# A change to a kernel

A Trainium2 kernel in raw Bass. Each change is traced through the code before it is run; then its result is given, and at the end why.

## The inputs

From the reference program:

~~~python
kernel_name = 'mk_gnn_ffn_d2_gnn_r8_006e86'
~~~

The reference program's inputs, by name, type and shape:

~~~text
x: float32 [1250, 512]
src: int32 [21250]
dst: int32 [21250]
edge_attr_128: float32 [21250, 128]
L0_gnn_Wk: float32 [512, 256]
L0_gnn_bk: float32 [256]
L0_gnn_Wq: float32 [512, 256]
L0_gnn_bq: float32 [256]
L0_gnn_Wv: float32 [512, 256]
L0_gnn_bv: float32 [256]
L0_gnn_Wa: float32 [256, 512]
L0_gnn_ba: float32 [512]
L0_gnn_Wf: float32 [512, 512]
L0_gnn_bf: float32 [512]
L0_ffn_router_w: float32 [64, 512]
L0_ffn_bias: float32 [64]
L0_ffn_shared_w_gate: float32 [2, 256, 512]
L0_ffn_shared_w_up: float32 [2, 256, 512]
L0_ffn_shared_w_down: float32 [2, 512, 256]
L0_ffn_w_gate: float32 [64, 256, 512]
L0_ffn_w_up: float32 [64, 256, 512]
L0_ffn_w_down: float32 [64, 512, 256]
L1_gnn_W1: float32 [512, 640]
L1_gnn_b1: float32 [512]
L1_gnn_W2: float32 [512, 512]
L1_gnn_b2: float32 [512]
L1_gnn_W_ih: float32 [1536, 512]
L1_gnn_W_hh: float32 [1536, 512]
L1_gnn_b_ih: float32 [1536]
L1_gnn_b_hh: float32 [1536]
L1_gnn_gamma: float32 [512]
L1_gnn_beta: float32 [512]
L1_gnn_run_mean: float32 [512]
L1_gnn_run_var: float32 [512]
L1_ffn_grid: float32 [12]
L1_ffn_w1_base: float32 [256, 512]
L1_ffn_w1_spline: float32 [256, 512, 8]
L1_ffn_w2_base: float32 [512, 256]
L1_ffn_w2_spline: float32 [512, 256, 8]
~~~

## The kernel

This version passes the check below. Parts that the changes do not touch are left out, as marked.

~~~python
from contextlib import ExitStack
import concourse.bass as bass
from concourse import mybir
ALU = mybir.AluOpType
ACT = mybir.ActivationFunctionType
AX_X = mybir.AxisListType.X
F32 = mybir.dt.float32
F32R = mybir.dt.float32r
F16 = mybir.dt.float16
I32 = mybir.dt.int32
U32 = mybir.dt.uint32
RMAX = bass.bass_isa.ReduceOp.max
P = 128
N = 1250
D = 512
KD = D // P
NB = 10
B = N // NB
E = 21250
T = E // B
TU = 4
U = -(-T // TU)
W = 125
ED = 128
H, DH = 8, 32
HV = H * DH
NE, TOPK = 64, 6
# ... lines 28 to 35 left out
SPANS = [(0, 512), (512, 512), (1024, N - 1024)]
# ... lines 37 to 46 left out
class Core:
    def __init__(self, nc, ctx):
        self.nc, self.sems, self.loads = nc, [], []
        sb = lambda name, shape, dt: ctx.enter_context(nc.sbuf_tensor(name, shape, dt))
        self.xT = sb("xT", [P, KD, N], F32)
        self.nT = sb("nT", [P, KD, N], F32)
        self.par = sb("par", [P, NPAR], F32)
        self.ident = sb("ident", [P, P], F32)
        self.meanw = sb("meanw", [P, P], F32)
        self.iota16 = sb("iota16", [B, N + W + 1], F16)
        self.zero16 = sb("zero16", [1, 512], F16)
        self.eps = sb("eps", [P, 1], F32)
# ... lines 59 to 68 left out
        self.ps = ctx.enter_context(nc.psum_tensor("ps", [P, 8, 512], F32))
        self.psf = self.ps[:, :, :].rearrange("p b c -> p (b c)")
    def sem(self, name):
        self.sems.append(self.nc.alloc_semaphore(name=name))
        return self.sems[-1]
# ... lines 74 to 77 left out
    def ahead(self, stack, name, shape, source):
        buf = stack.enter_context(self.nc.sbuf_tensor(name, shape, F32))
        self.loads.append((buf, source, self.sem(name + "_in")))
# ... lines 81 to 84 left out
def block_range(c, eng, b):
    lo = eng.value_load(c.tab[0:1, b:b + 1], min_val=0, max_val=U - 1)
    hi = eng.value_load(c.tab[0:1, NB + b:NB + b + 1], min_val=1, max_val=U)
    off = eng.value_load(c.tab[0:1, 2 * NB + b:2 * NB + b + 1], min_val=0, max_val=U * NB + U)
    return lo, hi, off
# ... lines 90 to 92 left out
    before = eng.value_load(c.utab[0:1, 2 * U + u:2 * U + u + 1], min_val=0, max_val=U * NB)
# ... lines 94 to 96 left out
def setup(c, d):
    nc = c.nc
    s_const, s_fill, s_pad = (c.sem("su_" + n) for n in ("const", "fill", "pad"))
    c.s_idx, c.s_x = c.sem("su_idx"), c.sem("su_x")
    with nc.Block() as block:
        @block.sync
        def _(sp):
            sp.dma_start(c.dstI[:, :], d["dst"]).then_inc(c.s_idx, 16)
            sp.wait_ge(s_pad, 1)
            sp.dma_start(c.srcI[:, 0:T], d["src"]).then_inc(c.s_idx, 16)
            sp.dma_start(c.xT[:, :, :], d["xT"]).then_inc(c.s_x, 16)
            sp.dma_start(c.par[:, :], d["par"]).then_inc(c.s_x, 16)
        @block.gpsimd
        def _(pool):
            pool.memset(c.srcI[:, :], 0).then_inc(s_pad, 1)
            pool.memset(c.ident[:, :], 0.0).then_inc(s_fill, 1)
            pool.memset(c.zero16[:, :], 0.0)
            pool.memset(c.meanw[:, :], 1.0 / D)
            pool.memset(c.eps[:, :], 1e-5)
            pool.memset(c.one[:, :], 1.0)
            pool.iota(c.iota16[:, :], pattern=[[1, N + W + 1]], base=0, channel_multiplier=0,
                      allow_small_or_imprecise_dtypes=True)
            pool.wait_ge(s_fill, 1)
            pool.affine_select(out=c.ident[:, :], in_=c.ident[:, :], compare_op=ALU.not_equal, fill=1.0,
                               base=0, pattern=[[-1, P]], channel_multiplier=1).then_inc(s_const, 1)
            pool.wait_ge(s_const, 1)
def unit_ranges(c, room):
    at = [0]
    def cut(parts, *shape):
        size = 1
        for n in shape:
# ... lines 128 to 130 left out
        return t if len(shape) == 1 else t.rearrange("p (a b) -> p a b", a=shape[0])
    both = cut(P, 2, U * TU)
    most = cut(P, 2, U * TU)
    thr = cut(1, NB, U)
    tile_no = cut(1, NB, U)
    hi_u = cut(1, 2, U)
    c1 = cut(1, NB, U)
    c2 = cut(1, NB, U)
    lo, hi, cnt, tabf = cut(1, NB), cut(1, NB), cut(1, NB), cut(1, 3 * NB)
    ublo, ubhi, ucnt, uone, upre = (cut(1, U) for _ in range(5))
    s_both, s_most, s_step, s_iota = (c.sem("ur_" + n) for n in ("both", "most", "step", "iota"))
# ... lines 142 to 145 left out
                  allow_small_or_imprecise_dtypes=True).then_inc(s_iota, 1)
        pool.wait_ge(s_both, 2)
        pool.partition_all_reduce(most[:, :, :], both[:, :, :], P, RMAX).then_inc(s_most, 1)
    def dve_part(dve):
        done = [0]
        def then(ins):
            done[0] += 1
            ins.then_inc(s_step, 1)
            dve.wait_ge(s_step, done[0])
        dve.memset(c.dstF[:, :], -1.0)
        dve.memset(c.srcF[:, :], -1.0)
        dve.memset(c.dstN[:, :], 1.0)
        then(dve.memset(both[:, :, :], -1e6))
        dve.wait_ge(c.s_idx, 32)
        then(dve.tensor_copy(c.dstF[:, 0:T], c.dstI[:, :]))
        dve.tensor_copy(c.srcF[:, 0:T], c.srcI[:, 0:T])
        dve.tensor_scalar(c.dstN[:, 0:T], c.dstF[:, 0:T], -1.0, None, ALU.mult)
        dve.tensor_copy(both[0:B, 0, 0:T], c.dstF[:, 0:T]).then_inc(s_both, 1)
        dve.tensor_scalar(both[0:B, 1, 0:T], c.dstF[:, 0:T], -1.0, None, ALU.mult).then_inc(s_both, 1)
        dve.wait_ge(s_most, 1)
        dve.wait_ge(s_iota, 1)
        then(dve.tensor_reduce(hi_u[:, :, :], most[0:1, :, :].rearrange("p a (u q) -> p a u q", q=TU),
                               AX_X, ALU.max))
        up = hi_u[0:1, 0:1, :].broadcast_to([1, NB, U])
        dn = hi_u[0:1, 1:2, :].broadcast_to([1, NB, U])
        then(dve.tensor_tensor(c1[:, :, :], up, thr[:, :, :], ALU.is_ge))
        then(dve.scalar_tensor_tensor(c2[:, :, :], dn, float(B - 1), thr[:, :, :], ALU.add, ALU.add))
        then(dve.scalar_tensor_tensor(c2[:, :, :], c2[:, :, :], 0.0, c1[:, :, :], ALU.is_ge, ALU.mult))
        then(dve.scalar_tensor_tensor(c1[:, :, :], tile_no[:, :, :], -1000.0, c2[:, :, :],
                                      ALU.add, ALU.mult))
        then(dve.tensor_reduce(lo[:, :], c1[:, :, :], AX_X, ALU.min))
        then(dve.tensor_scalar(lo[:, :], lo[:, :], 1000.0, float(U - 1), ALU.add, ALU.min))
        then(dve.scalar_tensor_tensor(c1[:, :, :], tile_no[:, :, :], 1.0, c2[:, :, :], ALU.add, ALU.mult))
        then(dve.tensor_reduce(hi[:, :], c1[:, :, :], AX_X, ALU.max))
        then(dve.scalar_tensor_tensor(hi[:, :], lo[:, :], 1.0, hi[:, :], ALU.add, ALU.max))
        then(dve.tensor_tensor(cnt[:, :], hi[:, :], lo[:, :], ALU.subtract))
        then(dve.memset(tabf[:, 2 * NB:2 * NB + 1], float(U)))
        for b in range(1, NB):
            a = 2 * NB + b
            then(dve.tensor_tensor(tabf[:, a:a + 1], tabf[:, a - 1:a], cnt[:, b - 1:b], ALU.add))
        then(dve.tensor_tensor(tabf[:, 2 * NB:], tabf[:, 2 * NB:], lo[:, :], ALU.subtract))
        then(dve.tensor_copy(tabf[:, 0:NB], lo[:, :]))
        then(dve.tensor_copy(tabf[:, NB:2 * NB], hi[:, :]))
        then(dve.tensor_copy(c.tab[:, :], tabf[:, :]))
        top, low = hi_u[0:1, 0, :], hi_u[0:1, 1, :]
        then(dve.tensor_scalar(ublo[:, :], low, -1.0, None, ALU.mult))
        then(dve.tensor_tensor(ubhi[:, :], top, ublo[:, :], ALU.subtract))
        reach = ubhi[:, :].rearrange("p (o u) -> p o u", o=1).broadcast_to([1, NB, U])
        then(dve.tensor_tensor(c1[:, :, :], reach, thr[:, :, :], ALU.is_ge))
        then(dve.tensor_reduce(ucnt[:, :], c1[:, :, :].rearrange("p b u -> p u b"), AX_X, ALU.add))
        then(dve.memset(uone[:, :], 1.0))
        then(dve.tensor_tensor_scan(upre[:, :], uone[:, :], ucnt[:, :], 0.0, ALU.mult, ALU.add))
        then(dve.tensor_tensor(upre[:, :], upre[:, :], ucnt[:, :], ALU.subtract))
        dve.tensor_copy(c.utab[:, 0:U], ublo[:, :])
        dve.tensor_copy(c.utab[:, U:2 * U], ucnt[:, :])
        then(dve.tensor_copy(c.utab[:, 2 * U:], upre[:, :]))
# ... lines 202 to 253 stand in the diff
        for k in range(kt):
            mm = pe.matmul(c.psf[:, at + a:at + a + w], weight(k, m), source(k)[:, a:a + w],
                           start=(k == 0), stop=(k == kt - 1))
    return mm
def tile_sum(c, bank, rows=P):
    return c.psf[0:rows, bank * 512:bank * 512 + N]
def attention(c, d):
    nc = c.nc
    with ExitStack() as ctx:
        sb = lambda name, shape, dt: ctx.enter_context(nc.sbuf_tensor(name, shape, dt))
        acc = sb("acc", [P, KD, N], F32)
        aggT, den = acc[:, 0:2, :], acc[:, 2:4, :]
        mid = ctx.enter_context(ExitStack())
        sm = lambda name, shape, dt: mid.enter_context(nc.sbuf_tensor(name, shape, dt))
        vs = sm("vs", [B, NB, H, 2 * DH], F32)
        count = sm("count", [B, NB, N], F32)
        by_head = lambda t: t.rearrange("p (h d) -> p h d", d=DH)
        all_k = lambda t, w: t.rearrange("p (o n) -> p o n", o=1).broadcast_to([P, KD, w])
        PIECES = [("qk", i, j) for i in range(len(SPANS)) for j in range(4)] + [("v", b, 0) for b in range(NB)]
        QK = 4 * len(SPANS)
        sizes = (8, 2, 2, 2, 2, 2, 1, 1, 1, 1)
        GROUPS = [range(sum(sizes[:b]), sum(sizes[:b + 1])) for b in range(NB)]
        FIRST, ROT, HL = 3, 5, 4
        bank = lambda r: FIRST + r % ROT
        with ExitStack() as cx:
            sf = lambda name, shape, dt: cx.enter_context(nc.sbuf_tensor(name, shape, dt))
            wqkv = sf("wqkv", [P, 3, KD, HV], F32)
            rstd = sf("rstd0", [P, N], F32)
            hl = sf("qkhl", [P, HL, 2, 512], F32R)
            dst1 = sf("dst1", [B, TU, B], F16)
            src1 = sf("src1", [B, TU, N], F16)
            s_wqkv, s_mean, s_cent, s_sq, s_var, s_std, s_rstd, s_norm, s_mm, s_hi, s_ev, s_tab, s_hot, s_free, \
                s_full, s_out = (c.sem("fr_" + n) for n in ("wqkv", "mean", "cent", "sq", "var", "std", "rstd", "norm",
                                                            "mm", "hi", "ev", "tab", "hot", "free", "full", "out"))
            s_st = [c.sem(f"fr_st{i}") for i in range(HL)]
            pool_ranges, dve_ranges = unit_ranges(c, acc[:, :, :].rearrange("p k n -> p (k n)"))
            mean, var = c.psf[:, 0:N], c.psf[:, 1536:1536 + N]
            block = cx.enter_context(nc.Block())
            @block.gpsimd
            def _(pool):
                pool_ranges(pool)
                pool.memset(vs[:, :, :, DH:], 1.0)
            @block.sync
            def _(sp):
                sp.dma_start(wqkv[:, :, :, :], d["wqkv"]).then_inc(s_wqkv, 16)
                for r in range(QK):
                    _, i, j = PIECES[r]
                    a, w = SPANS[i]
                    sp.wait_ge(s_ev, r + 1)
                    for part in range(2):
                        sp.dma_start(d["qk"][j // 2, part, j % 2 * P:j % 2 * P + P, a:a + w],
                                     hl[:, r % HL, part, 0:w].bitcast(F32)).then_inc(s_st[r % HL], 16)
                for i in range(HL):
                    sp.wait_ge(s_st[i], 32 * len(range(i, QK, HL)))
            @block.tensor
            def _(pe):
                pe.sem_inc(s_free, 2 + 2 * U)
                def piece(r):
# ... lines 312 to 314 left out
                    if kind == "qk":
                        a, w = SPANS[i]
                        pe.wait_ge(s_norm, i + 1)
                        for k in range(KD):
                            mm = pe.matmul(c.ps[:, bank(r), 0:w], wqkv[:, j // 2, k, j % 2 * P:j % 2 * P + P],
                                           c.nT[:, k, a:a + w], start=(k == 0), stop=(k == KD - 1))
                    else:
                        for k in range(KD):
                            mm = pe.matmul(c.ps[0:B, bank(r), 0:HV], c.nT[:, k, i * B:i * B + B], wqkv[:, 2, k, :],
# ... lines 324 to 326 left out
                for a, w in SPANS:
                    for k in range(KD):
                        mm = pe.matmul(mean[:, a:a + w], c.meanw[:, :], c.xT[:, k, a:a + w],
                                       start=(k == 0), stop=(k == KD - 1))
                    mm.then_inc(s_mean, 1)
                for i, (a, w) in enumerate(SPANS):
                    pe.wait_ge(s_sq, i + 1)
                    for k in range(KD):
                        mm = pe.matmul(var[:, a:a + w], c.meanw[:, :], acc[:, k, a:a + w],
                                       start=(k == 0), stop=(k == KD - 1))
                    mm.then_inc(s_var, 1)
                pe.wait_ge(s_wqkv, 16)
                pe.wait_ge(s_std, len(SPANS))
                for b in range(NB):
# ... lines 341 to 346 left out
                    lo, hi, off = block_range(c, pe, b)
                    for a, w in SPANS:
                        pe.matmul(c.psf[0:B, a:a + w], c.zero16[0:1, 0:B], c.zero16[0:1, 0:w],
                                  start=True, stop=False, skip_group_check=True)
                    with pe.Fori(lo, hi) as u:
                        for h in range(TU // 2):
                            pe.wait_ge(s_hot, (u + off) * 2 + h + 1)
                            for q in (2 * h, 2 * h + 1):
                                for a, w in SPANS:
                                    mm = pe.matmul(c.psf[0:B, a:a + w], dst1[:, q, :],
                                                   src1[:, q, a:a + w], start=False, stop=False,
                                                   skip_group_check=True)
                            mm.then_inc(s_free, 1)
                    for a, w in SPANS:
                        mm = pe.matmul(c.psf[0:B, a:a + w], c.zero16[0:1, 0:B], c.zero16[0:1, 0:w],
                                       start=False, stop=True, skip_group_check=True)
                    mm.then_inc(s_full, 1)
            @block.scalar
            def _(act):
                def high(r):
                    kind, i, j = PIECES[r]
                    if kind == "qk":
                        w = SPANS[i][1]
# ... lines 370 to 372 left out
                        act.activation(hl[:, r % HL, 0, 0:w], c.ps[:, bank(r), 0:w], ACT.Identity,
                                       bias=c.p("bq" if j < 2 else "bk", j % 2)).then_inc(s_hi, 1)
                for i, (a, w) in enumerate(SPANS):
                    act.wait_ge(s_cent, i + 1)
                    act.activation(acc[:, :, a:a + w], c.nT[:, :, a:a + w], ACT.Square).then_inc(s_sq, 1)
                for i, (a, w) in enumerate(SPANS):
                    act.wait_ge(s_var, i + 1)
                    act.activation(rstd[:, a:a + w], var[:, a:a + w], ACT.Sqrt, bias=c.eps[:, 0:1])\
                        .then_inc(s_std, 1)
# ... lines 382 to 388 left out
            def _(dve):
# ... lines 390 to 392 left out
                def evict(r):
                    kind, i, j = PIECES[r]
                    if kind == "qk":
                        w = SPANS[i][1]
                        dve.wait_ge(s_hi, r + 1)
                        dve.scalar_tensor_tensor(hl[:, r % HL, 1, 0:w], c.ps[:, bank(r), 0:w],
# ... lines 399 to 401 left out
                    else:
                        dve.wait_ge(s_mm, r + 1)
                        dve.tensor_tensor(vs[:, i, :, 0:DH], by_head(c.ps[0:B, bank(r), 0:HV]),
                                          by_head(c.p("bv", rows=B)), ALU.add).then_inc(s_ev, 1)
                for i, (a, w) in enumerate(SPANS):
                    dve.wait_ge(s_mean, i + 1)
                    dve.tensor_tensor(c.nT[:, :, a:a + w], c.xT[:, :, a:a + w], all_k(mean[:, a:a + w], w),
                                      ALU.subtract).then_inc(s_cent, 1)
                for i, (a, w) in enumerate(SPANS):
                    dve.wait_ge(s_std, i + 1)
                    dve.reciprocal(rstd[:, a:a + w], rstd[:, a:a + w]).then_inc(s_rstd, 1)
                    dve.wait_ge(s_rstd, i + 1)
                    dve.tensor_tensor(c.nT[:, :, a:a + w], c.nT[:, :, a:a + w], all_k(rstd[:, a:a + w], w), ALU.mult)\
                        .then_inc(s_norm, 1)
                for r in GROUPS[0]:
                    evict(r)
                for b in range(NB):
                    lo, hi, off = block_range(c, dve, b)
# ... lines 420 to 437 left out
        s_sc, s_ex, s_wt, s_av, s_raw, s_res = (c.sem("at_" + n) for n in ("sc", "ex", "wt", "av", "raw", "res"))
        s_stk = [c.sem(f"at_stk{i}") for i in range(4)]
        s_out = [c.sem(f"at_out{i}") for i in range(2)]
        scale = DH ** -0.5
# ... lines 442 to 450 left out
        with nc.Block() as block:
            @block.gpsimd
            def _(pool):
                for k in range(KD):
                    pool.tensor_tensor(c.xT[:, k, :], c.xT[:, k, :], c.nT[:, k, :], ALU.add).then_inc(s_res, 1)
            @block.sync
            def _(sp):
                def stack(head):
                    y = head % 4
                    for g in range(P // DH):
                        for to, which, part in ((qs, 0, g // 2), (ks, 1, g % 2)):
                            sp.dma_start(to[g * DH:g * DH + DH, y, :].bitcast(F32),
                                         d["qk"][which, part, head * DH:head * DH + DH, :]).then_inc(s_stk[y], 16)
# ... lines 464 to 482 left out
            def _(pe):
# ... lines 484 to 502 left out
                def values(t):
# ... lines 504 to 507 left out
                    for a, w in SPANS:
                        for y in range(2):
                            mm = pe.matmul(c.psf[y * 2 * DH:y * 2 * DH + 2 * DH, a:a + w], vs[:, b, 2 * pair + y, :],
                                           pair_weights(t)[:, y, a:a + w], start=(b == 0), stop=(b == NB - 1),
                                           skip_group_check=True)
# ... lines 513 to 520 left out
            def _(act):
                def take(pair):
# ... lines 523 to 525 left out
                    act.activation(raw[:, pair % 2, :], c.psf[:, 0:N], ACT.Copy).then_inc(s_raw, 1)
                for t in range(STEPS):
# ... lines 528 to 531 left out
                    for i, part in enumerate(PARTS):
                        act.wait_ge(s_sc, 3 * t + i + 1)
                        at, to = pair_scores(part), pair_weights(t)
                        if part == "rests":
                            ins = act.activation(to[:, :, MAIN:], at.rearrange("p (y n) -> p y n", y=2), ACT.Exp,
                                                 scale=scale)
# ... lines 538 to 544 left out
            def _(dve):
                for t in range(STEPS):
                    for y in range(2):
                        dve.wait_ge(s_ex, 3 * t + y + 2)
                        to = pair_weights(t)[:, y, :]
                        dve.tensor_tensor(to, to, count[:, t % NB, :], ALU.mult)\
                            .then_inc(s_wt, 1)
# ... lines 552 to 555 left out
        s_w, s_d, s_r, s_m1, s_m2, s_a1, s_a2 = (
            c.sem("ao_" + n) for n in ("w", "d", "r", "m1", "m2", "a1", "a2"))
        with nc.Block() as block:
            @block.sync
            def _(sp):
                sp.dma_start(waf[:, :, :], d["waf"]).then_inc(s_w, 16)
            @block.tensor
            def _(pe):
                pe.wait_ge(s_w, 16)
                for i, (a, w) in enumerate(SPANS):
                    for bank, first, kt, source, ready, full in ((0, 0, 2, aggT, 2 * (i + 1), s_m1),
                                                                 (KD, 2, KD, o1, KD * (i + 1), s_m2)):
                        pe.wait_ge(s_r if bank == 0 else s_a1, ready)
                        for m in range(KD):
                            if i and bank:
                                pe.wait_ge(s_a2, KD * (i - 1) + m + 1)
                            for k in range(kt):
                                mm = pe.matmul(c.ps[:, bank + m, 0:w], waf[:, first + k, m * P:m * P + P],
                                               source[:, k, a:a + w], start=(k == 0), stop=(k == kt - 1))
                            mm.then_inc(full, 1)
            @block.vector
            def _(dve):
                for i, (a, w) in enumerate(SPANS):
                    for k in range(2):
                        n, dn, ag = 2 * i + k, den[:, k, a:a + w], aggT[:, k, a:a + w]
                        dve.scalar_tensor_tensor(dn, dn, 0.0, dn, ALU.is_equal, ALU.add).then_inc(s_d, 1)
                        dve.wait_ge(s_d, 2 * n + 1)
                        dve.reciprocal(dn, dn).then_inc(s_d, 1)
                        dve.wait_ge(s_d, 2 * n + 2)
                        dve.scalar_tensor_tensor(ag, ag, 0.0, dn, ALU.max, ALU.mult).then_inc(s_r, 1)
                for i, (a, w) in enumerate(SPANS):
                    dve.wait_ge(s_a2, KD * (i + 1))
                    dve.tensor_tensor(c.xT[:, :, a:a + w], c.xT[:, :, a:a + w], o2[:, :, a:a + w], ALU.add)
            @block.scalar
            def _(act):
                for i, (a, w) in enumerate(SPANS):
                    for bank, to, bias, full, done in ((0, o1, "ba", s_m1, s_a1), (KD, o2, "bf", s_m2, s_a2)):
                        for m in range(KD):
                            act.wait_ge(full, KD * i + m + 1)
                            act.activation(to[:, m, a:a + w], c.ps[:, bank + m, 0:w], ACT.Relu, bias=c.p(bias, m))\
                                .then_inc(done, 1)
def routing(c, d, wexp, s_rgu, s_rdn, ahead):
    nc = c.nc
    with ExitStack() as ctx:
        sb = lambda name, shape, dt: ctx.enter_context(nc.sbuf_tensor(name, shape, dt))
# ... lines 601 to 621 left out
        before = sb("before", [B, B], F16)
        ones16 = sb("ones16", [B, B], F16)
        zero = sb("zero", [P, 2 * D], F32)
        s_lg, s_t, s_te, s_gu, s_sg, s_h, s_rank, s_dn, s_x, s_ex0, s_ex, s_mask, s_step, s_entry, \
            s_const, s_zero, s_init, s_scat, s_fill = (c.sem("ro_" + n) for n in (
                "lg", "t", "te", "gu", "sg", "h", "rank", "dn", "x", "ex0", "ex", "mask", "step",
                "entry", "const", "zero", "init", "scat", "fill"))
        s_rs = [c.sem(f"ro_rs{i}") for i in range(RS)]
        with nc.Block() as block:
            @block.sync
            def _(sp):
                sp.wait_ge(s_zero, 1)
                sp.dma_start(d["slots"].rearrange("(p r) t -> p (r t)", p=P), zero[:, 0:(CH + 1) * 2])\
                    .then_inc(s_init, 16)
                sp.dma_start(d["yrows"][DUMP:DUMP + 1, :], zero[0:1, 0:D]).then_inc(s_init, 16)
                for b in range(NB):
                    sp.wait_ge(s_te, b + 1)
                    sp.dma_start(d["nrows"][b * B:b * B + B, :], rows[:, b % RS, :]).then_inc(s_rs[b % RS], 16)
                for q in range(2):
                    sp.dma_start(wexp[:, q, 0:WGU], d["wexp"][q, :, 0:WGU]).then_inc(s_rgu[q], 16)
                    sp.dma_start(wexp[:, q, WGU:], d["wexp"][q, :, WGU:]).then_inc(s_rdn[q], 16)
                for i in range(RS):
                    sp.wait_ge(s_rs[i], 16 * len(range(i, NB, RS)))
                sp.wait_ge(s_init, 32)
            @block.gpsimd
            def _(pool):
                pool.memset(zero[:, :], 0.0).then_inc(s_zero, 1)
                pool.memset(ones16[:, :], 1.0).then_inc(s_fill, 1)
                pool.iota(ecol[:, :, :], pattern=[[0, NB], [2, NE]], base=0, channel_multiplier=0,
                          allow_small_or_imprecise_dtypes=True)
                pool.iota(tok[:, :], pattern=[[B, NB]], base=0, channel_multiplier=1,
                          allow_small_or_imprecise_dtypes=True)
                pool.wait_ge(s_fill, 1)
                pool.affine_select(out=before[:, :], in_=ones16[:, :], compare_op=ALU.is_gt, fill=0.0,
                                   base=0, pattern=[[1, B]], channel_multiplier=-1).then_inc(s_const, 1)
                pool.wait_ge(s_init, 32)
                for b in range(NB):
                    pool.wait_ge(s_entry, b + 1)
                    for k in range(TOPK):
                        pool.indirect_dma_start(
                            d["slots"], bass.IndirectOffsetOnAxis(ap=c.kidx[:, b, k:k + 1], axis=0),
                            entry[:, b, k, :], None, bounds_check=DUMP - 1, oob_is_err=False).then_inc(s_scat, 16)
                pool.wait_ge(s_scat, 16 * NB * TOPK)
# ... lines 665 to 712 left out
            def _(act):
                act.wait_ge(s_ex0, 1)
                act.activation(ex[:, :, :], ex[:, :, :], ACT.Exp).then_inc(s_ex, 1)
                for b in range(NB):
                    act.wait_ge(s_t, b + 1)
                    if b >= RS:
                        act.wait_ge(s_rs[b % RS], 16 * (b // RS))
                    act.activation(rows[:, b % RS, :], c.ps[0:B, b % 2, :], ACT.Copy).then_inc(s_te, 1)
                for m in range(FS // P):
                    act.wait_ge(s_gu, 2 * m + 1)
                    if m >= 2:
                        act.wait_ge(s_h, m - 1)
                    act.activation(sg[:, m % 2, :], tile_sum(c, 0), ACT.Silu).then_inc(s_sg, 1)
            @block.vector
            def _(dve):
# ... lines 728 to 739 left out
                dve.tensor_tensor(ex[:, :, :], ex[:, :, :], spread(mx[:, :]), ALU.subtract).then_inc(s_ex0, 1)
# ... lines 741 to 757 left out
                def hidden(m):
                    dve.wait_ge(s_gu, 2 * m + 2)
                    dve.wait_ge(s_sg, m + 1)
                    dve.tensor_tensor(hs[:, m, :], sg[:, m % 2, :], tile_sum(c, 3), ALU.mult).then_inc(s_h, 1)
# ... lines 762 to 783 left out
                for m in range(KD):
                    dve.wait_ge(s_dn, m + 1)
                    dve.scalar_tensor_tensor(c.xT[:, m, :], tile_sum(c, m % 2 * 3), 1.0 / SH, c.xT[:, m, :],
                                             ALU.mult, ALU.add).then_inc(s_x, 1)
def experts(c, d, wexp, s_rgu, s_rdn):
    nc = c.nc
    NQ = 4
    with ExitStack() as ctx:
        sb = lambda name, shape, dt: ctx.enter_context(nc.sbuf_tensor(name, shape, dt))
# ... lines 793 to 803 left out
        s_tab, s_idx, s_idn, s_go, s_t, s_xh, s_xl, s_gu, s_sg, s_he, s_hh, s_hl, s_dn, s_y = (
            c.sem("ex_" + n) for n in ("tab", "idx", "idn", "go", "t", "xh", "xl", "gu", "sg", "he", "hh", "hl",
                                       "dn", "y"))
        s_ghi, s_glo, s_dhi, s_dlo = (c.sem("ex_" + n) for n in ("ghi", "glo", "dhi", "dlo"))
        s_g = [c.sem(f"ex_g{i}") for i in range(2)]
        s_st = [c.sem(f"ex_st{i}") for i in range(NQ)]
        ydst = d["yrows"][0:DUMP, :].rearrange("(p e) f -> p e f", p=CH)
        GU, DN = slice(0, WGU), slice(WGU, WEXP)
        with nc.Block() as block:
# ... lines 813 to 839 left out
            def _(pool):
                pool.wait_ge(s_idx, 1)
                with pool.Fori(0, NE // 2) as i:
                    for q in range(2):
                        pool.wait_ge(s_t, i * 2 + q + 1)
                        pool.tensor_copy(idn[:, q, :], idx[:, bass.ds(i * 4 + 2 * q, 2)]).then_inc(s_idn, 1)
                        pool.wait_ge(s_idn, i * 2 + q + 1)
                        pool.sem_inc(s_go, 1)
                        for h in range(2):
                            pool.indirect_dma_start(
                                xg[:, q, h, :], None, d["nrows"],
                                bass.IndirectOffsetOnAxis(ap=idn[:, q, h:h + 1], axis=0)).then_inc(s_g[q], 16)
# ... lines 852 to 911 left out
            def _(act):
                act.wait_ge(s_idx, 2)
                def weights(e, q, part, raw, size, used, to):
# ... lines 915 to 918 left out
                    act.activation(wh[:, s, part], wexp[:, s, part], ACT.Copy).then_inc(to, 1)
# ... lines 920 to 930 left out
                def silu(e, q):
# ... lines 932 to 935 left out
                    act.activation(sg[:, s, :], c.ps[:, 2 + 2 * s, 0:2 * CAP], ACT.Silu).then_inc(s_sg, 1)
# ... lines 937 to 977 left out
            def _(dve):
# ... lines 979 to 990 left out
                def columns(e, q):
# ... lines 992 to 994 left out
                    dve.tensor_tensor(two(xl[:, s, :, :]), c.ps[:, 0:2, 0:2 * CAP], two(xh[:, s, :, :]).bitcast(F32),
                                      ALU.subtract).then_inc(s_xl, 1)
# ... lines 997 to 1031 left out
    PS = 4
    with ExitStack() as ctx:
        part = ctx.enter_context(nc.sbuf_tensor("part", [B, PS, TOPK, D], F32))
        s_p = [c.sem(f"co_p{i}") for i in range(PS)]
        s_sum, s_x = c.sem("co_sum"), c.sem("co_x")
        with nc.Block() as block:
            @block.gpsimd
            def _(pool):
                for b in range(NB):
                    if b >= PS:
                        pool.wait_ge(s_sum, b - PS + 1)
                    for k in range(TOPK):
                        pool.indirect_dma_start(
                            part[:, b % PS, k, :], None, d["yrows"],
                            bass.IndirectOffsetOnAxis(ap=c.kidx[:, b, k:k + 1], axis=0)).then_inc(s_p[b % PS], 16)
            @block.tensor
            def _(pe):
                for b in range(NB):
                    pe.wait_ge(s_p[b % PS], 16 * TOPK * (b // PS + 1))
                    if b >= 2:
                        pe.wait_ge(s_x, b - 1)
                    for m in range(KD):
                        for k in range(TOPK):
                            mm = pe.matmul(c.ps[:, b % 2, m * B:m * B + B], part[:, b % PS, k, m * P:m * P + P],
                                           c.ident[0:B, 0:B], start=(k == 0), stop=(k == TOPK - 1))
                    mm.then_inc(s_sum, 1)
            @block.vector
            def _(dve):
                for b in range(NB):
                    dve.wait_ge(s_sum, b + 1)
                    to = c.xT[:, :, b * B:b * B + B]
                    dve.tensor_tensor(to, to, c.ps[:, b % 2, 0:KD * B].rearrange("p (m n) -> p m n", n=B),
                                      ALU.add).then_inc(s_x, 1)
def feed_forward(c, d):
    nc = c.nc
    with ExitStack() as ctx:
        c.kidx = ctx.enter_context(nc.sbuf_tensor("kidx", [B, NB, TOPK], U32))
        s_rgu, s_rdn = ([c.sem(f"ex_{n}{q}") for q in range(2)] for n in ("rgu", "rdn"))
# ... lines 1070 to 1077 left out
def edge_network(c, d):
    nc = c.nc
    with ExitStack() as ctx:
        sb = lambda name, shape, dt: ctx.enter_context(nc.sbuf_tensor(name, shape, dt))
# ... lines 1082 to 1085 left out
        s_mm, s_add = (c.sem("ed_" + n) for n in ("mm", "add"))
        s_rs = [c.sem(f"ed_rs{i}") for i in range(2)]
        with nc.Block() as block:
            @block.sync
            def _(sp):
                for b in range(NB):
                    sp.wait_ge(s_add, b + 1)
                    sp.dma_start(d["prows"][b * B:b * B + B, :], rows[:, b % 2, :]).then_inc(s_rs[b % 2], 16)
                for i in range(2):
                    sp.wait_ge(s_rs[i], 16 * NB // 2)
            @block.tensor
            def _(pe):
                pe.wait_ge(s_w1a, 16)
                pe.wait_ge(s_w1b, 16)
                for b in range(NB):
                    if b >= 2:
                        pe.wait_ge(s_add, b - 1)
                    for k in range(KD):
                        mm = pe.matmul(c.ps[0:B, b % 2, :], c.nT[:, k, b * B:b * B + B], w1a[:, k, :],
                                       start=(k == 0), stop=(k == KD - 1))
                    mm.then_inc(s_mm, 1)
            @block.vector
            def _(dve):
                spline_constants(c, dve)
                for b in range(NB):
                    dve.wait_ge(s_mm, b + 1)
                    if b >= 2:
                        dve.wait_ge(s_rs[b % 2], 16 * (b // 2))
                    dve.tensor_tensor(rows[:, b % 2, :], c.ps[0:B, b % 2, :], c.p("b1", rows=B), ALU.add)\
                        .then_inc(s_add, 1)
# ... lines 1116 to 1123 left out
        s_edge, s_pre, s_msg, s_dist, s_hot, s_seg, s_add, s_zero, s_wh, s_wl, s_ah, s_al = (
            c.sem("eg_" + n) for n in ("edge", "pre", "msg", "dist", "hot", "seg", "add", "zero", "wh", "wl", "ah", "al"))
        s_a = [c.sem(f"eg_a{i}") for i in range(2)]
        s_g = [c.sem(f"eg_g{i}") for i in range(4)]
# ... lines 1128 to 1131 left out
        with nc.Block() as block:
            @block.sync
            def _(sp):
                for u in range(U):
                    if u >= 2:
                        sp.wait_ge(s_al, u - 1)
                    w = len(tiles_of(u)) * B
                    sp.dma_start(attr[:, u % 2, 0:w], d["attr"][:, u * TU * B:u * TU * B + w]).then_inc(s_a[u % 2], 16)
            @block.gpsimd
            def _(pool):
                pool.memset(c.ST[:, :, :], 0.0).then_inc(s_zero, 1)
                for t in range(T):
                    p = t // 2
                    if t % 2 == 0 and p >= 4:
                        pool.wait_ge(s_pre, p - 3)
                    pool.indirect_dma_start(
                        pg[:, p % 4, t % 2, :], None, d["prows"],
                        bass.IndirectOffsetOnAxis(ap=c.srcI[:, t:t + 1], axis=0)).then_inc(s_g[p % 4], 16)
# ... lines 1150 to 1183 left out
            def _(dve):
                dve.sem_inc(s_add, 1)
                def split(u):
# ... lines 1187 to 1190 left out
                    dve.tensor_tensor(al[:, u % 2, 0:w], attr[:, u % 2, 0:w], ah[:, u % 2, 0:w].bitcast(F32),
                                      ALU.subtract).then_inc(s_al, 1)
# ... lines 1193 to 1200 left out
                def add(u):
                    base, count, n = unit_windows(c, dve, u)
                    with dve.Fori(0, count) as k:
# ... lines 1204 to 1206 left out
                        dve.tensor_tensor(to, to, c.ps[:, ACC, 0:KD * W].rearrange("p (m n) -> p m n", n=W),
                                          ALU.add).then_inc(s_add, 1)
                dve.wait_ge(s_wh, 1)
                dve.tensor_tensor(wl[:, :], w1b[:, :], wh[:, :].bitcast(F32), ALU.subtract).then_inc(s_wl, 1)
# ... lines 1211 to 1222 left out
            def _(act):
# ... lines 1224 to 1233 left out
                for u in range(U):
# ... lines 1235 to 1242 left out
                    with act.Fori(0, count) as k:
                        act.wait_ge(s_hot, n + k + 1)
                        at = window(c, base, k)
                        for q in range(m):
                            ins = act.activation(dist[:, q, :], c.iota16[:, at], ACT.Square,
                                                 bias=c.dstN[:, u * TU + q:u * TU + q + 1])
# ... lines 1249 to 1251 left out
                        act.activation(hot[:, 0:m, :], dist[:, 0:m, :], ACT.Relu, scale=-1.0,
                                       bias=c.one[0:B, 0:1]).then_inc(s_hot, 1)
def cell(c, d, w2, s_w2):
    nc = c.nc
    with ExitStack() as ctx:
        sb = lambda name, shape, dt: ctx.enter_context(nc.sbuf_tensor(name, shape, dt))
# ... lines 1258 to 1270 left out
        s_whh, s_wih, s_ones, s_diag, s_db, s_dbe, s_mm, s_a, s_free, s_step, s_std, s_r, s_n, s_tn, s_t, s_u, \
            s_x, s_bs = (c.sem("ce_" + n) for n in ("whh", "wih", "ones", "diag", "db", "dbe", "mm", "a", "free",
                                                    "step", "std", "r", "n", "tn", "t", "u", "x", "bs"))
        with nc.Block() as block:
            @block.sync
            def _(sp):
                sp.dma_start(whh[:, :, :], d["whh"]).then_inc(s_whh, 16)
                sp.dma_start(wih[:, :, :], d["wih"]).then_inc(s_wih, 16)
            @block.gpsimd
            def _(pool):
                pool.memset(ones[:, :], 1.0).then_inc(s_ones, 1)
# ... lines 1282 to 1318 left out
            def _(act):
                act.activation(sc[:, :], c.p("var"), ACT.Sqrt, bias=c.eps[:, 0:1]).then_inc(s_std, 1)
                act.wait_ge(s_bs, 1)
                for m in range(KD):
# ... lines 1323 to 1331 left out
                    act.activation(rr[:, :], tile_sum(c, 3), ACT.Sigmoid, bias=bs[:, m:m + 1]).then_inc(s_free, 1)
# ... lines 1333 to 1338 left out
                    act.activation(zz[:, m % 2, :], zz[:, m % 2, :], ACT.Identity, scale=sc[:, m:m + 1],
                                   bias=sh[:, m:m + 1]).then_inc(s_u, 1)
            @block.vector
            def _(dve):
# ... lines 1343 to 1347 left out
                for b in range(NB):
# ... lines 1349 to 1352 left out
                    if b >= 1:
                        dve.wait_ge(s_db, b)
                        dve.tensor_copy(degb[:, (b - 1) * B:b * B], c.ps[:, 6 + (b - 1) % 2, 0:B]).then_inc(s_dbe, 1)
                dve.wait_ge(s_db, NB)
                dve.tensor_copy(degb[:, (NB - 1) * B:], c.ps[:, 6 + (NB - 1) % 2, 0:B]).then_inc(s_dbe, 1)
                dve.wait_ge(s_std, 1)
                then(dve.reciprocal(sc[:, :], sc[:, :]))
                then(dve.tensor_tensor(sc[:, :], sc[:, :], c.p("gamma"), ALU.mult))
                then(dve.tensor_tensor(sh[:, :], sc[:, :], c.p("mean"), ALU.mult))
                then(dve.tensor_tensor(sh[:, :], c.p("beta"), sh[:, :], ALU.subtract))
                dve.tensor_tensor(bs[:, :], c.p("bih")[:, 0:8], c.p("bhh")[:, 0:8], ALU.add).then_inc(s_bs, 1)
                dve.wait_ge(s_dbe, NB)
                for m in range(KD):
                    dve.wait_ge(s_mm, m + 1)
                    dve.scalar_tensor_tensor(aT[:, m, :], degb[:, :], c.p("b2", m), tile_sum(c, m % 2 * 3),
                                             ALU.mult, ALU.add).then_inc(s_a, 1)
                for m in range(KD):
# ... lines 1370 to 1372 left out
                    dve.tensor_tensor(v, v, rr[:, :], ALU.mult).then_inc(s_r, 1)
# ... lines 1374 to 1381 left out
                    dve.tensor_tensor(zz[:, m % 2, :], tt[:, :], v, ALU.add).then_inc(s_t, 1)
                    then(dve.tensor_tensor(c.xT[:, m, :], c.xT[:, m, :], c.nT[:, m, :], ALU.add))
                    dve.wait_ge(s_u, m + 1)
                    dve.tensor_tensor(c.xT[:, m, :], c.xT[:, m, :], zz[:, m % 2, :], ALU.add).then_inc(s_x, 1)
# ... lines 1386 to 1392 left out
def spline_constants(c, dve):
    s_step, done = c.sem("kc_step"), [0]
# ... lines 1395 to 1419 left out
def spline_network(c, d):
    nc = c.nc
    with ExitStack() as ctx:
        sb = lambda name, shape, dt: ctx.enter_context(nc.sbuf_tensor(name, shape, dt))
# ... lines 1424 to 1426 left out
        XW, WIDE = KD * B, (KD + KH) * B
# ... lines 1428 to 1432 left out
        sq, ra, rb, lf, rt = (sb("k" + n, [P, 2, WIDE], F32) for n in ("sq", "ra", "rb", "lf", "rt"))
        ft = sb("ft", [P, RF, WIDE], F32)
        src = sb("ksrc", [P, 2, WIDE], F32)
        s_ws1, s_ws1o, s_ws2, s_x, s_sq, s_cube, s_r, s_lf, s_rt, s_ft, s_si, s_mm, s_sum, s_h, s_o = (
            c.sem("kn_" + n) for n in ("ws1", "ws1o", "ws2", "x", "sq", "cube", "r", "lf", "rt", "ft", "si", "mm",
# ... lines 1438 to 1444 left out
        def passes(eng, one, end=NB):
# ... lines 1446 to 1452 left out
        def scale(eng, w, i):
            return eng.tensor_scalar(w[:, :, 1 + i, :], w[:, :, 1 + i, :], kcol(C0, i), None, ALU.mult)
        with nc.Block() as block:
            @block.gpsimd
            def _(pool):
                def inputs(t, y):
                    if not fixed(t) or t >= 2:
                        pool.wait_ge(s_cube, (t - 1) * NKNOT + 2)
                        pool.wait_ge(s_si, t - 1)
                    chunk = slice(t * B, t * B + B) if fixed(t) else bass.ds(t * B, B)
                    pool.tensor_copy(src[:, y, 0:XW].rearrange("p (k n) -> p k n", n=B), c.nT[:, :, chunk])\
                        .then_inc(s_x, 1)
                inputs(0, 0)
                pool.wait_ge(s_w2, 16)
                for i in range(NBAS):
                    scale(pool, w2, i).then_inc(s_ws2, 1)
                def one(t, y):
                    if not fixed(t) or t + 1 < NB:
                        inputs(t + 1, 1 - y)
                passes(pool, one, NB - 2)
            @block.vector
            def _(dve):
# ... lines 1475 to 1478 left out
                for i in range(0, NBAS, 2):
                    scale(dve, w1, i).then_inc(s_ws1, 1)
                def output(t, y):
                    dve.wait_ge(s_sum, t + 1)
                    to = c.xT[:, :, (t - 2) * B:(t - 1) * B] if fixed(t) else c.xT[:, :, bass.ds((t - 2) * B, B)]
                    dve.tensor_tensor(to, to, c.ps[:, 2 + y, 0:KD * B].rearrange("p (m n) -> p m n", n=B),
                                      ALU.add).then_inc(s_o, 1)
                def one(t, y):
# ... lines 1487 to 1492 left out
                    def cubes(j):
                        dve.wait_ge(s_sq, t * NKNOT + j + 1)
                        dve.scalar_tensor_tensor(cube[:, j % RT, cs], x, kcol(NEG, j), sq[:, j % 2, cs],
                                                 ALU.add, ALU.mult).then_inc(s_cube, 1)
                    for j in range(4):
                        cubes(j)
                    for i in range(NBAS):
# ... lines 1500 to 1502 left out
                        dve.scalar_tensor_tensor(lf[:, r, cs], cube[:, i % RT, cs], 0.0, ra[:, r, cs],
                                                 ALU.max, ALU.subtract).then_inc(s_lf, 1)
                        dve.wait_ge(s_r, m * 2 + 2)
                        dve.wait_ge(s_cube, t * NKNOT + i + 5 + 2)
                        dve.scalar_tensor_tensor(rt[:, r, cs], cube[:, (i + 4) % RT, cs], 0.0, rb[:, r, cs],
                                                 ALU.min, ALU.add).then_inc(s_rt, 1)
# ... lines 1509 to 1511 left out
                        dve.scalar_tensor_tensor(ft[:, (1 + i) % RF, cs], rt[:, r, cs], kcol(KAP, i), lf[:, r, cs],
                                                 ALU.mult, ALU.max).then_inc(s_ft, 1)
# ... lines 1514 to 1518 left out
            def _(act):
# ... lines 1520 to 1523 left out
                def one(t, y):
# ... lines 1525 to 1530 left out
                    def square(j):
                        act.wait_ge(s_cube, t * NKNOT + j + 1)
                        act.activation(sq[:, j % 2, cs], x, ACT.Square, bias=kcol(NEG, j)).then_inc(s_sq, 1)
# ... lines 1534 to 1552 left out
            def _(pe):
                pe.sem_inc(s_mm, RF)
                def one(t, y):
# ... lines 1556 to 1566 left out
                    for f in range(NF):
# ... lines 1568 to 1571 left out
                        for w, K, first, M, out in layers:
# ... lines 1573 to 1577 left out
                            for m in range(M):
                                for k in range(K):
                                    a = (first + k) * B
                                    mm = pe.matmul(out[:, m * B:m * B + B], w[:, k, f, m * P:m * P + P],
                                                   ft[:, f % RF, a:a + B], start=False, stop=False,
                                                   skip_group_check=True)
# ... lines 1584 to 1589 left out
def finish(c, d):
    s_out = c.sem("out")
    with c.nc.Block() as block:
        @block.sync
        def _(sp):
            sp.dma_start(d["out"], c.xT[:, :, :]).then_inc(s_out, 16)
            sp.wait_ge(s_out, 16)
# ... lines 1597 to 1608 left out
    a["xT"] = tile(v["x"].T)
# ... lines 1610 to 1648 left out
    for name, shape in (("slots", ((CH + 1) * P, 2)), ("nrows", (N, D)), ("yrows", (DUMP + 1, D)), ("prows", (N, D)),
                        ("qk", (2, 2, HV, N))):
# ... lines 1651 to 1655 left out
~~~

## The check

Each version is built for the chip and then run in the instruction-level simulator with its race detector on. The run must end, and the outputs must be finite and agree with the reference within bounds. A version can fail by a data race, a semaphore race, a deadlock, NaN or inf, wrong values, a read of memory that it has not written, or a refusal by the build. The simulator fills memory that was never written with NaN and refuses most reads of bytes that still belong to an earlier tile.

## Change 1, to the kernel above

~~~diff
--- before.py
+++ after.py
@@ -202,52 +202,108 @@
     return pool_part, dve_part
 def layernorm(c, name):
     nc = c.nc
+    LW, PER = 2 * B, 2
+    LS = N // LW
     with ExitStack() as ctx:
-        sq = ctx.enter_context(nc.sbuf_tensor(name + "sq", [P, KD, N], F32))
-        rstd = ctx.enter_context(nc.sbuf_tensor(name + "rstd", [P, N], F32))
-        s_mean, s_cent, s_sq, s_var, s_std, s_rstd = (
-            c.sem(name + n) for n in ("mean", "cent", "sq", "var", "std", "rstd"))
-        mean, var = c.psf[:, 0:N], c.psf[:, 1536:1536 + N]
-        all_k = lambda t, w: t.rearrange("p (o n) -> p o n", o=1).broadcast_to([P, KD, w])
+        sb = lambda n, shape: ctx.enter_context(nc.sbuf_tensor(name + n, shape, F32))
+        sq = sb("sq", [P, KD, N])
+        part = sb("part", [P, 2, N])
+        rstd = sb("rstd", [B, NB])
+        s_p1, s_p2, s_px, s_mean, s_cent, s_sq, s_var, s_std, s_rstd, s_wide, s_norm = (c.sem(name + n) for n in (
+            "p1", "p2", "px", "mean", "cent", "sq", "var", "std", "rstd", "wide", "norm"))
+        mean, wide = (lambda i: c.ps[:, i % 2, 0:LW]), (lambda i: c.ps[:, 4 + i % 2, 0:LW])
+        var = lambda i: c.ps[0:B, 2 + i % 2, 0:PER]
+        all_k = lambda t: t.rearrange("p (o n) -> p o n", o=1).broadcast_to([P, KD, LW])
+        span = lambda i: slice(i * LW, i * LW + LW)
         loads, c.loads = c.loads, []
         with nc.Block() as block:
             @block.sync
             def _(sp):
                 for buf, source, s in loads:
                     sp.dma_start(buf[(slice(None),) * len(buf.shape)], source).then_inc(s, 16)
+            @block.gpsimd
+            def _(pool):
+                for i in range(LS):
+                    w = span(i)
+                    pool.tensor_tensor(part[:, 0, w], c.xT[:, 0, w], c.xT[:, 1, w], ALU.add).then_inc(s_p1, 1)
+                    pool.tensor_tensor(part[:, 1, w], c.xT[:, 2, w], c.xT[:, 3, w], ALU.add).then_inc(s_p2, 1)
+                    pool.wait_ge(s_p1, i + 1)
+                    pool.wait_ge(s_p2, i + 1)
+                    pool.tensor_tensor(part[:, 0, w], part[:, 0, w], part[:, 1, w], ALU.add).then_inc(s_px, 1)
             @block.tensor
             def _(pe):
-                for a, w in SPANS:
-                    for k in range(KD):
-                        mm = pe.matmul(mean[:, a:a + w], c.meanw[:, :], c.xT[:, k, a:a + w],
-                                       start=(k == 0), stop=(k == KD - 1))
-                    mm.then_inc(s_mean, 1)
-                for i, (a, w) in enumerate(SPANS):
+                def average(i):
+                    pe.wait_ge(s_px, i + 1)
+                    if i >= 2:
+                        pe.wait_ge(s_cent, i - 1)
+                    pe.matmul(mean(i), c.meanw[:, :], part[:, 0, span(i)], start=True, stop=True).then_inc(s_mean, 1)
+                def variance(i):
                     pe.wait_ge(s_sq, i + 1)
-                    for k in range(KD):
-                        mm = pe.matmul(var[:, a:a + w], c.meanw[:, :], sq[:, k, a:a + w],
-                                       start=(k == 0), stop=(k == KD - 1))
+                    if i >= 2:
+                        pe.wait_ge(s_std, i - 1)
+                    for y in range(PER):
+                        b = i * PER + y
+                        for k in range(KD):
+                            mm = pe.matmul(var(i)[:, y:y + 1], sq[:, k, b * B:b * B + B], c.meanw[:, 0:1],
+                                           start=(k == 0), stop=(k == KD - 1), skip_group_check=True)
                     mm.then_inc(s_var, 1)
+                def widen(i):
+                    pe.wait_ge(s_rstd, i + 1)
+                    if i >= 2:
+                        pe.wait_ge(s_norm, i - 1)
+                    for y in range(PER):
+                        b = i * PER + y
+                        mm = pe.matmul(wide(i)[:, y * B:y * B + B], rstd[:, b:b + 1].broadcast_to([B, P]),
+                                       c.ident[0:B, 0:B], start=True, stop=True, skip_group_check=True)
+                    mm.then_inc(s_wide, 1)
+                average(0)
+                average(1)
+                for i in range(LS):
+                    variance(i)
+                    if i + 2 < LS:
+                        average(i + 2)
+                    if i:
+                        widen(i - 1)
+                widen(LS - 1)
             @block.vector
             def _(dve):
-                for i, (a, w) in enumerate(SPANS):
+                def center(i):
+                    w = span(i)
                     dve.wait_ge(s_mean, i + 1)
-                    dve.tensor_tensor(c.nT[:, :, a:a + w], c.xT[:, :, a:a + w], all_k(mean[:, a:a + w], w),
-                                      ALU.subtract).then_inc(s_cent, 1)
-                for i, (a, w) in enumerate(SPANS):
+                    dve.tensor_tensor(c.nT[:, :, w], c.xT[:, :, w], all_k(mean(i)), ALU.subtract).then_inc(s_cent, 1)
+                def invert(i):
                     dve.wait_ge(s_std, i + 1)
-                    dve.reciprocal(rstd[:, a:a + w], rstd[:, a:a + w]).then_inc(s_rstd, 1)
-                    dve.wait_ge(s_rstd, i + 1)
-                    dve.tensor_tensor(c.nT[:, :, a:a + w], c.nT[:, :, a:a + w], all_k(rstd[:, a:a + w], w), ALU.mult)
+                    cols = rstd[:, i * PER:i * PER + PER]
+                    dve.reciprocal(cols, cols).then_inc(s_rstd, 1)
+                def scale(i):
+                    w = span(i)
+                    dve.wait_ge(s_wide, i + 1)
+                    dve.wait_ge(s_cent, i + 1)
+                    dve.tensor_tensor(c.nT[:, :, w], c.nT[:, :, w], all_k(wide(i)), ALU.mult).then_inc(s_norm, 1)
+                center(0)
+                center(1)
+                for i in range(LS):
+                    invert(i)
+                    if i + 2 < LS:
+                        center(i + 2)
+                    if i:
+                        scale(i - 1)
+                scale(LS - 1)
             @block.scalar
             def _(act):
-                for i, (a, w) in enumerate(SPANS):
+                def square(i):
+                    w = span(i)
                     act.wait_ge(s_cent, i + 1)
-                    act.activation(sq[:, :, a:a + w], c.nT[:, :, a:a + w], ACT.Square).then_inc(s_sq, 1)
-                for i, (a, w) in enumerate(SPANS):
+                    act.activation(sq[:, :, w], c.nT[:, :, w], ACT.Square).then_inc(s_sq, 1)
+                def root(i):
                     act.wait_ge(s_var, i + 1)
-                    act.activation(rstd[:, a:a + w], var[:, a:a + w], ACT.Sqrt, bias=c.eps[:, 0:1])\
-                        .then_inc(s_std, 1)
+                    act.activation(rstd[:, i * PER:i * PER + PER], var(i), ACT.Sqrt,
+                                   bias=c.eps[0:B, 0:1]).then_inc(s_std, 1)
+                square(0)
+                for i in range(LS):
+                    if i + 1 < LS:
+                        square(i + 1)
+                    root(i)
 def linear(c, pe, weight, source, m, kt, bank):
     at = bank * 512
     for a, w in SPANS:
~~~

### Trace

1. Hunk by hunk. There is one hunk, in `layernorm`.
 - Constants: `LW=250`, `PER=2`, `LS=5` replace the three SPANS.
 - Buffers: `sq` stays [128,4,1250]. `part` [128,2,1250] is new. `rstd` shrinks to [125,10].
 - PSUM: mean uses banks 0/1, var uses banks 2/3 (125 rows, 2 columns), wide uses banks 4/5.
 - Semaphores: new p1, p2, px, wide, norm.
 - Pool: a new stream of three adds per span.
 - PE: average, variance and widen, interleaved.
 - DVE: center, invert, scale. ACT: square, root.

2. Coverage. Spans are 0:250, 250:500, 500:750 and so on to 1000:1250, which is exactly N. Blocks b=2i+y give columns b*125, so i=0 covers 0:250, i=2 covers 500:750, i=4 covers 1000:1250. Each variance matmul therefore reads only columns of `sq` that `square(i)` wrote. A mean row takes 250*4 = 1000 bytes, inside one 2048-byte bank. The two widen outputs occupy columns 0:125 and 125:250.

3. Pool stream. Does the third add see finished inputs? It writes `part[:,0,w]` from both halves. `pool.wait_ge(s_p1, i + 1)` and `pool.wait_ge(s_p2, i + 1)` come before it, and each semaphore has one increment per trip, so count i+1 means trip i. The Trainium skill's GPSIMD page warns that consecutive Pool instructions are not ordered across cores; here both waits are present and the partitions match anyway. The next trip writes another span. The in-place add has identical input and output patterns. All operands are SBUF fp32, so no PSUM reaches Pool. `xT` is only read by Pool and DVE in this block.

4. Mean value. `part[:,0]` becomes x0+x1+x2+x3. One matmul against `meanw` (1/512 in every entry) sums 128 partitions and yields the mean over D=512 in all 128 rows. PE waits `s_px >= i+1`, after the final add. Does average read the intermediate sum? No, `s_px` is incremented only by the third add.

5. Mean bank reuse. average(2) writes bank 0, last read by center(0). It waits `s_cent >= 1`, which is center(0) complete. average(4) waits for 3, which is center(2). average(3) waits for 2, which is center(1) on bank 1. While DVE reads bank 0, PE may write 1, 2 to 5, never that bank, so no bank collision appears.

6. Variance. The stationary operand is `sq[:, k, b*B:b*B+B]` [128,125], moving is `meanw[:, 0:1]` [128,1], so the output is [125,1] in column y. `start` at y=1 clears the written bits of the whole bank while column 0 holds a finished sum. The PSUM page states that bits are cleared, not data, and nothing accumulates into column 0 again. ACT then reads both columns. The order is y outer, k inner, so groups are not interleaved. The bank's other columns are never read. Bank reuse: variance(2) waits `s_std >= 1`, root(0) done; variance(4) waits for 3, root(2) done.

7. Root and invert. `rstd[:, 2i:2i+2]` is written by ACT from a [125,2] PSUM operand, with bias `c.eps[0:B,0:1]`, filled by Pool in setup. DVE waits `s_std >= i+1`, then inverts in place and increments `s_rstd`. Two columns per trip, five trips, fill all ten. ACT writing columns 2:4 while DVE inverts 0:2 touches disjoint bytes.

8. Widen. The stationary is `rstd[:, b:b+1].broadcast_to([B,P])`, K=125, M=128 with step 0 along the free dimension; moving is `ident[0:B,0:B]`. Is a zero step legal? The SBUF page describes later dims as element steps along the partition and dim 0 here still steps one row, so the encoding holds it. The result at (m,n) is sum over k of rstd[k,b]*ident[k,n] = rstd[n,b], the wanted value in every one of 128 rows. Both operands are F32. `ident` comes from setup: memset, then the affine select that puts 1 on the diagonal. Off-diagonal zeros multiply finite values only, as all 125 rows of `rstd` are written. Each `start` clears bits but not the first half's data. Reuse: widen(2) waits `s_norm >= 1`, scale(0); widen(4) waits for 3, scale(2).

9. Scale. It reads and writes `nT`. Is ACT still squaring that span? scale(i) waits `s_wide`; widen(i) waited `s_rstd`, invert(i) waited `s_std`, root(i) waited `s_var`, and variance(i) waited `s_sq >= i+1`. The read is finished by that chain. The same-engine dependency on center(i) is covered by `dve.wait_ge(s_cent, i + 1)`. Input count from PSUM is one in both center and scale.

10. Deadlock walk. PE issues a0 a1 v0 a2 v1 a3 w0 v2 a4 w1 v3 w2 v4 w3 w4. DVE issues c0 c1 i0 c2 i1 c3 s0 i2 c4 s1 i3 s2 i4 s3 s4. ACT issues q0 q1 r0 q2 r1 q3 r2 q4 r3 r4.
 - First: a0, a1 give c0, c1, then q0, q1; v0 runs, r0 gives std=1, a2 has cent>=1, i0 and c2 run.
 - Then q2 (cent 3) and v1 (sq 2), r1, a3, w0, i1, c3, s0.
 - Middle: q3 needs cent 4, given; v2 needs sq 3 and std 1, given; r2, a4, w1, i2, c4 (mean 5), s1.
 - Last: q4 needs cent 5; v3 needs sq 4, std 2; r3; w2 needs rstd 3, norm 1; i3; s2; v4 needs sq 5, std 3; r4; i4; w3 needs norm 2; s3; w4 needs rstd 5 and norm 3, from s2; s4. No cycle.

11. Semaphore races. Every semaphore has a single producing engine and monotone thresholds, so no wait can be met by a different engine's increment. Five more semaphores per call are allocated; whether lines 74 to 77 free them is left out, and the total cannot be formed.

12. Space. Before: 20000+5000 bytes per partition. After: 20000+10000+40, growth 5040. Resident buffers at each call depend on omitted lines, so the total cannot be formed. The name suffixes are distinct, each prefixed by `name`.

13. Removed waits. The old `s_rstd` wait on DVE guarded its own use of `rstd`; DVE no longer reads `rstd` after the reciprocal, and PE waits instead. Loads on SP are unchanged.

14. Weighing. No fault was traced. The riskiest new access is widen's zero-step stationary read of freshly inverted `rstd`, closed for order by `pe.wait_ge(s_rstd, i + 1)`. What remains is space or semaphore exhaustion in unseen lines. The forecast is a pass.

Verdict before the run: it passes the check (chance of passing: 87 in 100).

### Result

The version passed the check. It also gave the right result on a Trainium2 chip.

## Why change 1 passed

A near version failed with a data race:

~~~text
PsumBankConflict: PSUM bank conflict (core 0): PE WRITE(ps) and the earlier DVE READ(ps) both use PSUM bank 0, partitions 0-31, and nothing orders them: the earlier instruction is DVE instruction #593 and engine PE is only synchronized with DVE instructions through #592.
Prior Instruction I-3509 : DVE TensorTensor wait:S[ln1_mean]>=1 out=[dt.float32@nT_set:[[5000, 128], [1250, 4], [1, 250]]] in=[dt.float32@xT_set:[[5000, 128], [1250, 4], [1, 250]], dt.float32@ps_set:[[4096, 128], [0, 4], [1, 250]]] op=AluOpType.subtract  update:S[ln1_cent]++1
[cut]
~~~

From that version to this one (the hunks that bear on the fault; one other is left out):

~~~diff
--- before.py
+++ after.py
@@ -210,15 +210,11 @@
         part = sb("part", [P, 2, N])
         rstd = sb("rstd", [B, NB])
-        s_p1, s_p2, s_px, s_mean, s_cent, s_sq, s_var, s_std, s_rstd, s_wide = (
-            c.sem(name + n) for n in ("p1", "p2", "px", "mean", "cent", "sq", "var", "std", "rstd", "wide"))
-        mean, wide = c.psf[:, 0:N], c.psf[:, 2048:2048 + N]
-        var = c.ps[0:B, 3, 0:NB]
+        s_p1, s_p2, s_px, s_mean, s_cent, s_sq, s_var, s_std, s_rstd, s_wide, s_norm = (c.sem(name + n) for n in (
+            "p1", "p2", "px", "mean", "cent", "sq", "var", "std", "rstd", "wide", "norm"))
+        mean, wide = (lambda i: c.ps[:, i % 2, 0:LW]), (lambda i: c.ps[:, 4 + i % 2, 0:LW])
+        var = lambda i: c.ps[0:B, 2 + i % 2, 0:PER]
         all_k = lambda t: t.rearrange("p (o n) -> p o n", o=1).broadcast_to([P, KD, LW])
         span = lambda i: slice(i * LW, i * LW + LW)
         loads, c.loads = c.loads, []
-        def pieces(i):
-            a, end = i * LW, i * LW + LW
-            cut = end // 512 * 512
-            return [(a, cut), (cut, end)] if a < cut < end else [(a, end)]
         with nc.Block() as block:
             @block.sync
@@ -239,24 +235,25 @@
                 def average(i):
                     pe.wait_ge(s_px, i + 1)
-                    for a, end in pieces(i):
-                        mm = pe.matmul(mean[:, a:end], c.meanw[:, :], part[:, 0, a:end], start=True, stop=True,
-                                       skip_group_check=True)
-                    mm.then_inc(s_mean, 1)
+                    if i >= 2:
+                        pe.wait_ge(s_cent, i - 1)
+                    pe.matmul(mean(i), c.meanw[:, :], part[:, 0, span(i)], start=True, stop=True).then_inc(s_mean, 1)
                 def variance(i):
                     pe.wait_ge(s_sq, i + 1)
-                    for b in range(i * PER, i * PER + PER):
+                    if i >= 2:
+                        pe.wait_ge(s_std, i - 1)
+                    for y in range(PER):
+                        b = i * PER + y
                         for k in range(KD):
-                            mm = pe.matmul(var[:, b:b + 1], sq[:, k, b * B:b * B + B], c.meanw[:, 0:1],
+                            mm = pe.matmul(var(i)[:, y:y + 1], sq[:, k, b * B:b * B + B], c.meanw[:, 0:1],
                                            start=(k == 0), stop=(k == KD - 1), skip_group_check=True)
                     mm.then_inc(s_var, 1)
                 def widen(i):
                     pe.wait_ge(s_rstd, i + 1)
-                    for a, end in pieces(i):
-                        for b in range(i * PER, i * PER + PER):
-                            lo, hi = max(a, b * B), min(end, b * B + B)
-                            if lo < hi:
-                                mm = pe.matmul(wide[:, lo:hi], rstd[:, b:b + 1].broadcast_to([B, P]),
-                                               c.ident[0:B, lo - b * B:hi - b * B], start=True, stop=True,
-                                               skip_group_check=True)
+                    if i >= 2:
+                        pe.wait_ge(s_norm, i - 1)
+                    for y in range(PER):
+                        b = i * PER + y
+                        mm = pe.matmul(wide(i)[:, y * B:y * B + B], rstd[:, b:b + 1].broadcast_to([B, P]),
+                                       c.ident[0:B, 0:B], start=True, stop=True, skip_group_check=True)
                     mm.then_inc(s_wide, 1)
                 average(0)
@@ -274,5 +271,5 @@
                     w = span(i)
                     dve.wait_ge(s_mean, i + 1)
-                    dve.tensor_tensor(c.nT[:, :, w], c.xT[:, :, w], all_k(mean[:, w]), ALU.subtract).then_inc(s_cent, 1)
+                    dve.tensor_tensor(c.nT[:, :, w], c.xT[:, :, w], all_k(mean(i)), ALU.subtract).then_inc(s_cent, 1)
                 def invert(i):
                     dve.wait_ge(s_std, i + 1)
@@ -283,5 +280,5 @@
                     dve.wait_ge(s_wide, i + 1)
                     dve.wait_ge(s_cent, i + 1)
-                    dve.tensor_tensor(c.nT[:, :, w], c.nT[:, :, w], all_k(wide[:, w]), ALU.mult)
+                    dve.tensor_tensor(c.nT[:, :, w], c.nT[:, :, w], all_k(wide(i)), ALU.mult).then_inc(s_norm, 1)
                 center(0)
                 center(1)
~~~

The easiest break is PE writing a PSUM bank that DVE is still reading. PE issues `average(0)` and `average(1)` back to back, while `center(0)` may start once `s_mean` is 1.

The near version had `mean, wide = c.psf[:, 0:N], c.psf[:, 2048:2048 + N]`. Spans 0:250 and 250:500 both lie in bank 0, and its `average` had no `s_cent` wait. The message names bank 0 and a DVE subtract waiting for `ln1_mean` >= 1, with a [1, 250] span: this is `center(0)`. The PE write is not printed. It is likely `average(1)`, because `variance(0)` waits for `s_sq`, which orders every later PE instruction behind `center(0)`.

The passing version uses `c.ps[:, i % 2, 0:LW]`, so `average(1)` writes bank 1. From trip 2 the bank is reused, and `pe.wait_ge(s_cent, i - 1)` makes `average(2)` follow `center(0)`. Banks 2/3 have `pe.wait_ge(s_std, i - 1)`, and banks 4/5 have `pe.wait_ge(s_norm, i - 1)` with the new increment in `scale`.

The deciding rule is in the PSUM skill page and the message: two engines may not touch one bank and quadrant unordered, even at disjoint columns.

The trace in hindsight. The forecast was right. Step 5 decided it: banks alternate, `average(2)` waits for count 1 and `average(4)` for 3. Steps 6 and 8 close the variance and widen banks the same way. Recounted: the three engine orders in step 10, the growth of 5040 bytes per partition, and the five added semaphores all match the code. Steps 11 and 12 left semaphore supply and space open because lines are left out. The pass settles both for the build, and the separate chip run gave the right result.

To carry over. When a full-row PSUM result is split into spans that pipeline PE against a reader, map each span to its 512-column bank. For every bank written again, find what orders the write behind the reader, such as a wait on the reader's semaphore or on an engine that waited for it, since disjoint columns do not protect it.
